# A change to a kernel

A Trainium2 kernel in Tile. Each change is traced through the code before it is run; then its result is given, and at the end why.

## The inputs

The reference program's inputs, by name, type and shape:

~~~text
x: float32 [2, 1024, 256]
cond_2048: float32 [2, 512]
cond_1024: float32 [2, 256]
mask_BxS_ik0: int32 [2, 1024]
mask_BxS_ff1: float32 [2, 1024]
L0_cond_ln_g: float32 [256]
L0_cond_ln_b: float32 [256]
L0_cond_ada_w: float32 [768, 512]
L0_cond_ada_b: float32 [768]
L0_cond_in_proj_w: float32 [1024, 256]
L0_cond_conv_w: float32 [512, 4]
L0_cond_conv_b: float32 [512]
L0_cond_x_proj_w: float32 [96, 512]
L0_cond_dt_proj_w: float32 [512, 64]
L0_cond_dt_proj_b: float32 [512]
L0_cond_A_log: float32 [512, 16]
L0_cond_D_param: float32 [512]
L0_cond_out_proj_w: float32 [256, 512]
L1_cond_norm1_g: float32 [256]
L1_cond_norm1_b: float32 [256]
L1_cond_norm2_g: float32 [256]
L1_cond_norm2_b: float32 [256]
L1_cond_Wx: float32 [512, 256]
L1_cond_bx: float32 [512]
L1_cond_Wz: float32 [512, 256]
L1_cond_bz: float32 [512]
L1_cond_Wf: float32 [256, 512]
L1_cond_bf: float32 [256]
L1_cond_Wada: float32 [768, 512]
L1_cond_bada: float32 [768]
L1_cond_Wc1: float32 [512, 512]
L1_cond_bc1: float32 [512]
L1_cond_Wc2: float32 [512, 512]
L1_cond_bc2: float32 [512]
L1_cond_Wdbc1: float32 [96, 512]
L1_cond_Wdt1: float32 [512, 64]
L1_cond_bdt1: float32 [512]
L1_cond_Alog1: float32 [512, 16]
L1_cond_Dp1: float32 [512]
L1_cond_Wdbc2: float32 [96, 512]
L1_cond_Wdt2: float32 [512, 64]
L1_cond_bdt2: float32 [512]
L1_cond_Alog2: float32 [512, 16]
L1_cond_Dp2: float32 [512]
L2_cond_norm_scale: float32 [256]
L2_cond_norm_bias: float32 [256]
L2_cond_Wq: float32 [256, 256]
L2_cond_bq: float32 [256]
L2_cond_Wk: float32 [256, 256]
L2_cond_bk: float32 [256]
L2_cond_Wv: float32 [256, 256]
L2_cond_bv: float32 [256]
L2_cond_film_emb_W: float32 [512, 512]
L2_cond_film_emb_b: float32 [512]
L2_cond_film_norm_scale: float32 [256]
L2_cond_film_norm_bias: float32 [256]
L2_cond_film_out_W: float32 [256, 256]
L2_cond_film_out_b: float32 [256]
L3_cond_norm_w: float32 [256]
L3_cond_norm_b: float32 [256]
L3_cond_q_w: float32 [256, 256]
L3_cond_q_b: float32 [256]
L3_cond_k_w: float32 [256, 256]
L3_cond_k_b: float32 [256]
L3_cond_v_w: float32 [256, 256]
L3_cond_v_b: float32 [256]
L3_cond_emb_w: float32 [512, 512]
L3_cond_emb_b: float32 [512]
L3_cond_sb_norm_w: float32 [256]
L3_cond_sb_norm_b: float32 [256]
L3_cond_out_w: float32 [256, 256]
L3_cond_out_b: float32 [256]
~~~

## The kernel

This version passes the check below. Parts that the changes do not touch are left out, as marked.

~~~python
from contextlib import ExitStack
import concourse.bass as bass
import concourse.tile as tile
from concourse import mybir
from concourse._compat import with_exitstack
from concourse.bass import ts
from concourse.bass_utils import run_bass_kernel_spmd
from concourse.masks import make_identity
F32 = mybir.dt.float32
I32 = mybir.dt.int32
AF = mybir.ActivationFunctionType
ALU = mybir.AluOpType
AX = mybir.AxisListType
B, T, D, DI, N, R = 2, 1024, 256, 512, 16, 64
H, DH = 16, 16
P = 128
NT = T // P
NS, DS = 4, 32
# ... lines 19 to 25 stand in the diff
    ("ln_g0", 2), ("ln_b0", 2), ("ada_b0", 4), ("conv_w", 16), ("conv_b", 4),
    ("dt_b0", 4), ("D0", 4), ("Alog0", 64),
    ("n2g", 2), ("n2b", 2), ("bx", 4), ("bz", 4), ("bc1", 4), ("bc2", 4),
    ("dt_b1", 4), ("dt_b2", 4), ("D1", 4), ("D2", 4), ("Alog1", 64), ("Alog2", 64),
    ("ng2", 2), ("nb2", 2), ("bk2", 2), ("emb_b2", 4), ("fg2", 2), ("fb2", 2),
    ("ng3", 2), ("nb3", 2), ("bq3", 4), ("bk3", 4), ("emb_b3", 4), ("fg3", 2), ("fb3", 2),
    ("mask3", 16),
):
    _COLS[_name] = (_NCOLS, _n)
    _NCOLS += _n
_ROWS = {n: i for i, n in enumerate(("bf1", "bq2", "bv2", "bo2", "bv3", "bo3"))}
@with_exitstack
def kernel_body(ctx: ExitStack, tc: tile.TileContext, a: dict, out: bass.AP):
# ... lines 39 to 58 stand in the diff
        return dram.tile(list(shape), F32, tag=name, name=name)
    work = [0]
    def mm(o, w, x, **kw):
        work[0] += x.shape[-1]
        nc.tensor.matmul(o, w, x, **kw)
    def flip(o, x):
        work[0] += P // 2
        nc.tensor.transpose(o, x, ident)
    cols = const.tile([P, _NCOLS], F32, tag="cols", name="cols")
    nc.sync.dma_start(cols, a["cols"])
    cT = const.tile([P, 4, B], F32, tag="cT", name="cT")
    nc.sync.dma_start(cT, a["condT"])
    mcol_i = const.tile([P, B * NT], I32, tag="mcol_i", name="mcol_i")
    nc.sync.dma_start(mcol_i, a["mask_i_cols"])
    ident = const.tile([P, P], F32, tag="ident", name="ident")
    make_identity(nc, ident)
# ... lines 75 to 80 left out
    blk = const.tile([P, P], F32, tag="blk", name="blk")
    nc.gpsimd.memset(blk, 1.0)
    blk3 = blk.rearrange("p (j i) -> p j i", i=DH)
    nc.gpsimd.affine_select(
        out=blk3, in_=blk3, compare_op=ALU.is_ge, fill=0.0, base=0,
        pattern=[[-DH, 8], [0, DH]], channel_multiplier=1,
    )
    nc.gpsimd.affine_select(
        out=blk3, in_=blk3, compare_op=ALU.is_ge, fill=0.0, base=DH - 1,
        pattern=[[DH, 8], [0, DH]], channel_multiplier=-1,
    )
    sel = const.tile([1, P], F32, tag="sel", name="sel")
# ... lines 93 to 98 left out
    def col(name, i=0, n=1):
        at, size = _COLS[name]
        assert i + n <= size
        return cols[:, at + i : at + i + n]
    def row(name):
        t = small.tile([1, D], F32, tag="row", name="row", bufs=1)
        nc.sync.dma_start(t, a["rows"][:, ts(_ROWS[name], D)])
        return t
# ... lines 107 to 112 left out
    sc = const.tile([P, 4, B], F32, tag="sc", name="sc")
    nc.scalar.activation(sc, cT, AF.Silu)
    def small_t(shape, tag, bufs=2):
        return small.tile(list(shape), F32, tag=tag, name=tag, bufs=bufs)
    def load_k(name, width):
        tiles = []
# ... lines 119 to 125 left out
        ps = bank()
# ... lines 127 to 139 left out
        ps = bank()
# ... lines 141 to 162 left out
    def cond_first():
        w = load_k("ada_w0", 2 * D)
        cond["aff0"] = affine(cond_cols(w, "ada_b0", 4), 2, 0, "ln_g0", "ln_b0", "aff0")
        def gates():
            scb = spread_cond()
            brow, w = abuf((1, D)), abuf((P, 4, D))
# ... lines 169 to 174 left out
            for b in range(B):
                cond["gate0"].append(
# ... lines 177 to 180 left out
    def cond_later():
        scb = spread_cond()
        brow = abuf((1, 3 * D))
        nc.sync.dma_start(brow, a["ada_row1"])
        w = load_k("ada_w1", 3 * D)
        g1 = abuf((P, 2, D))
        nc.sync.dma_start(g1[:, 0, :], a["norm1_g"].partition_broadcast(P))
        nc.sync.dma_start(g1[:, 1, :], a["norm1_b"].partition_broadcast(P))
        yield
        for b in range(B):
            o = cond_rows(w, scb, brow, 0, b, f"shift1_{b}")
            yield
# ... lines 193 to 199 stand in the diff
            nc.gpsimd.tensor_tensor(s, s, g1[:, 0, :], ALU.mult)
            cond["s1"].append(s)
            cond["o1"].append(o)
            yield
        for i in (2, 3):
            w = load_k(f"emb_w{i}", 2 * D)
            cond[f"aff{i}"] = affine(
# ... lines 207 to 215 stand in the diff
        nc.sync.dma_start(t, a[name])
        return t
    def positions(src, i):
        return src[ts(i, 512), :].rearrange("(t p) d -> p t d", p=P)
    def pipe(*pairs):
        last = None
# ... lines 222 to 227 stand in the diff
        yield
    def stats(src):
        mv = small_t((P, 4, 2), "mv", 4)
        for j in range(4):
            st = small_t((P, 6), "st", 4)
            nc.vector.bn_stats(st, src[:, j, :])
            nc.vector.bn_aggr(mv[:, j, :], st)
        return mv
    def root(mv):
        r = small_t((P, 4), "rstd", 4)
        nc.scalar.activation(r, mv[:, :, 1], AF.Ln, bias=eps)
        nc.scalar.activation(r, r, AF.Exp, scale=-0.5)
        return r
    def refine(mv, r):
        q = small_t((P, 4), "newt", 4)
        nc.vector.scalar_tensor_tensor(q, mv[:, :, 1], EPS, r, ALU.add, ALU.mult)
        nc.vector.tensor_tensor(q, q, r, ALU.mult)
        nc.vector.tensor_scalar(q, q, -0.5, 1.5, ALU.mult, ALU.add)
        nc.vector.tensor_tensor(r, r, q, ALU.mult)
        nc.vector.scalar_tensor_tensor(q, mv[:, :, 0], -1.0, r, ALU.mult, ALU.mult)
        return q
    def scaled(src, r, q):
        o = abuf((P, 4, D))
        for j in range(4):
            nc.scalar.activation(
                o[:, j, :], src[:, j, :], AF.Identity,
                bias=q[:, j : j + 1], scale=r[:, j : j + 1],
            )
        return o
    def normed(src, res):
        mvs = []
        for t in src:
            mvs.append(stats(t))
            yield
        rs = [root(mv) for mv in mvs]
        yield
        qs = [refine(mv, r) for mv, r in zip(mvs, rs)]
        yield
# ... lines 266 to 285 stand in the diff
        for k in range(n):
            mm(
                ps, w[:, k, wat + m * P : wat + (m + 1) * P], src[k][:, ts(ch, 512)],
# ... lines 289 to 297 stand in the diff
                res.append(abuf())
            kw = {} if bias is None else {"bias": bias(m)}
            nc.scalar.activation(res[-1][:, ts(ch, 512)], ps, AF.Identity, **kw)
        def leave(m):
            if func is AF.Silu:
                silu(res[-1])
            if to is not None:
                nc.sync.dma_start(to[ts(m, P), :], res[-1])
            if not keep:
                res.pop()
            if count is not None:
                count.append(m)
        ps = project(w, wat, src, 0, 0)
        yield
        for m in range(4):
            take(m, 0, ps)
            ps = project(w, wat, src, m, 1)
            yield
            take(m, 1, ps)
            if m < 3:
                ps = project(w, wat, src, m + 1, 0)
            if func is AF.Silu:
# ... lines 320 to 322 left out
    def by_position(w, src, t2, bias=None):
        ps = bank().rearrange("p (t d) -> p t d", t=2)
        n = len(src)
        for i in range(2):
            for k in range(n):
                mm(
                    ps[:, i, :], src[k][:, ts(2 * t2 + i, P)], w[:, k, :],
                    start=(k == 0), stop=(bias is None and k == n - 1),
                )
            if bias is not None:
                mm(ps[:, i, :], ones, bias, start=False, stop=True)
# ... lines 334 to 347 stand in the diff
        return t
    def ssm_inputs(key, u, w_xp, w_dt, dt_b, st):
        dbl = abuf((R + 2 * N, T))
        def low(ch):
            ps = bank()
            for k in range(4):
                mm(
                    ps[: R + 2 * N, :], w_xp[:, k, :], u[k][:, ts(ch, 512)],
# ... lines 356 to 358 left out
        def take(ch, ps):
            nc.scalar.copy(dbl[:, ts(ch, 512)], ps[: R + 2 * N, :])
        yield from pipe(*(
            (lambda ch=ch: low(ch), lambda ps, ch=ch: take(ch, ps)) for ch in range(2)
        ))
        st["bc"] = dbuf((2 * N, T), f"bc_{key}")
        nc.sync.dma_start(st["bc"], dbl[R : R + 2 * N, :])
        st["dt"] = dbuf((2, DI, T), f"dt_{key}")
        def high(d, ch):
            ps = bank()
            mm(ps, w_dt[:, ts(d, P)], dbl[:R, ts(ch, 512)], start=True, stop=True)
            return ps
        def parts(d, ch, ps, dt, dtu):
            nc.scalar.activation(dt[:, ts(ch, 512)], ps, AF.Abs, bias=col(dt_b, d))
            nc.scalar.activation(dtu[:, ts(ch, 512)], ps, AF.Relu, bias=col(dt_b, d))
        ps = high(0, 0)
        yield
        for d in range(4):
            dt, dtu = abuf(), abuf()
# ... lines 378 to 392 left out
    def layer0(b, st):
# ... lines 394 to 400 left out
        xn = [abuf() for _ in range(2)]
# ... lines 402 to 436 left out
    def layer1(b, x0, st1, st2):
        mz = []
        xn = []
# ... lines 440 to 448 left out
        def first():
            while not written[b]:
                yield 2 * T
            xt = [abuf((P, 4, D)) for _ in range(2)]
            for i in range(2):
                nc.sync.dma_start(xt[i], positions(x0, i))
            w_xz = weight("xz_w", 2, 2 * DI)
            st1["x"] = dbuf((T, D), f"x1{b}")
            yield 2 * T
            skip = []
            yield from normed(xt, skip)
            for v in skip:
                nc.vector.tensor_tensor(v, v, twice(cond["s1"][b], 4), ALU.mult)
                nc.gpsimd.tensor_tensor(v, v, twice(cond["o1"][b], 4), ALU.add)
                yield
            o = []
            yield from normed(skip, o)
            for i, v in enumerate(skip):
                nc.gpsimd.tensor_tensor(v, v, twice(cond["gate1"][b], 4), ALU.mult)
                nc.gpsimd.tensor_tensor(xt[i], xt[i], v, ALU.add)
                nc.sync.dma_start(positions(st1["x"], i), xt[i])
                yield
            xn.extend(abuf() for _ in range(2))
            yield from channels(
                o, xn, AF.Identity, lambda c: col("n2g", c), lambda c: col("n2b", c)
            )
            yield from projected(
                w_xz, DI, xn, AF.Identity, lambda m: col("bz", m), mz
            )
            st2["g"] = dbuf((DI, T), f"g1{b}")
            yield from projected(
                w_xz, 0, xn, AF.Silu, lambda m: col("bx", m), [], False, st2["g"], st2["gates"]
# ... lines 481 to 487 stand in the diff
            xr = small_t((P, 2, D), "xr")
            nc.sync.dma_start(xr, part(src, t2))
# ... lines 490 to 501 stand in the diff
    class Behind:
        def __init__(self):
            self.queue = []
            self.credit = 0
        def add(self, *steps):
            self.queue.extend(steps)
        def first(self, steps):
            self.queue.insert(0, steps)
        def step(self):
            while self.queue:
# ... lines 512 to 518 stand in the diff
        def slot(self, columns):
# ... lines 520 to 525 stand in the diff
                self.step()
    behind = Behind()
    class Scan:
        def __init__(self, key, nA, Dp, rev, gate, add=None):
            self.st = {"key": key, "have": [], "gates": []}
            self.nA, self.Dp, self.rev, self.gate, self.add = nA, Dp, rev, gate, add
            self.bc = [[None] * NK, [None] * NK]
            self.sp, self.ys, self.rest, self.res = {}, {}, {}, []
        def load_bc(self, k):
            for w in range(2):
                t = bcp.tile([P, T], F32, tag="bc", name="bc")
                at = w * N + k * NS
                nc.sync.dma_start(
                    t,
                    self.st["bc"][at : at + NS, :].unsqueeze(0).to_broadcast([DS, NS, T]),
                )
                self.bc[w][k] = t
        def load_spread(self, c, w):
            behind.until(lambda: len(self.st["have"]) > c // 4)
            t = spread.tile([P, T], F32, tag=f"sp{w}", name=f"sp{w}")
            nc.sync.dma_start(
                t,
                self.st["dt"][w, c * DS : (c + 1) * DS, :]
                .unsqueeze(1).to_broadcast([DS, NS, T]),
            )
            self.sp[c, w] = t
        def load_rest(self, d):
            srcs = {"u": self.st["u"]}
            if self.add is not None:
                srcs["y"] = self.add.st["y"]
# ... lines 556 to 566 left out
        def decay(self, c, k):
            dA = wide("dA")
            at = c * NK + k
# ... lines 570 to 575 left out
        def tile(self, c, k, dA, e):
            far = k % 2 == 1 and c % 2 == 0
            h = e if far else dA
            if self.rev:
                nc.vector.tensor_tensor_scan(
                    h[:, ::-1], dA[:, ::-1], e[:, ::-1], 0.0, ALU.mult, ALU.add
                )
            else:
                nc.vector.tensor_tensor_scan(h, dA, e, 0.0, ALU.mult, ALU.add)
            eng = nc.gpsimd if far else nc.vector
            eng.tensor_tensor(e, h, self.bc[1][k], ALU.mult)
# ... lines 587 to 599 left out
        def fold(self, d, cp, k, es):
            for ch in range(2):
                for j, e in enumerate(es):
                    at = (2 * cp + j) * DS
# ... lines 604 to 607 left out
        def finish(self, d):
            t = yp.tile([P, T], F32, tag="y", name="y")
            if self.gate:
                nc.vector.tensor_tensor(t, self.ys[d], self.rest[d]["g"], ALU.mult)
                self.res.append(t)
            else:
                if d == 0:
                    self.st["y"] = dbuf((DI, T), f"y_{self.st['key']}")
                nc.scalar.copy(t, self.ys[d])
                nc.sync.dma_start(self.st["y"][ts(d, P), :], t)
    def chain(scans, rates, after):
# ... lines 619 to 622 left out
        made = {"decay": {}, "inputs": {}}
        def ahead(n, kind):
# ... lines 625 to 632 left out
        def following(p):
            q = p - pairs[p][3] + NK
            if q < len(pairs):
                i, d, cp, _ = pairs[q]
# ... lines 637 to 650 left out
        for p, (i, d, cp, k) in enumerate(pairs):
# ... lines 652 to 662 left out
            ahead(2 * p + 2, "inputs")
            if k == 2 and nxt:
                nxt[0].load_spread(nxt[1] + 1, 1)
            ahead(2 * p + 1, "decay")
            if p:
                fold(p - 1)
            first = cp == 0 and k == 0
            ended = first and p and ((i, d - 1) if d else (i - 1, 3))
            if ended and not scans[ended[0]].gate:
                scans[ended[0]].finish(ended[1])
            behind.slot(rates[i])
            s.tile(4 * d + 2 * cp, k, made["decay"].pop(2 * p), made["inputs"][2 * p])
            if ended:
                if scans[ended[0]].gate:
                    scans[ended[0]].finish(ended[1])
# ... lines 678 to 681 left out
            ahead(2 * p + 2, "decay")
            if k == 2 and nxt:
                nxt[0].load_spread(nxt[1] + 1, 0)
            ahead(2 * p + 3, "inputs")
            behind.slot(rates[i])
            s.tile(4 * d + 2 * cp + 1, k, made["decay"].pop(2 * p + 1), made["inputs"][2 * p + 1])
            if final and i + 1 < len(scans):
                scans[i + 1].load_bc(k)
# ... lines 690 to 798 stand in the diff
                rq[:, ts(t2, 2), :].rearrange("p t h -> p (t h)").unsqueeze(2)
# ... lines 800 to 908 stand in the diff
        s20 = Scan("20", negA[2], "D2", True, True, s10)
        s11 = Scan("11", negA[1], "D1", False, False)
        s21 = Scan("21", negA[2], "D2", True, True, s11)
        p00, p01 = layer0(0, s00.st), layer0(1, s01.st)
        p10, p20 = layer1(0, x0[0], s10.st, s20.st)
        p11, p21 = layer1(1, x0[1], s11.st, s21.st)
        later = cond_later()
        def out0(b, y):
            yield from residual(
                y, weight("out_w0", 4, D), None, cond["gate0"][b], a["x"][b], x0[b]
            )
            written[b] = True
        def out1(b, x1, y):
            yield from residual(
                y, weight("f_w", 4, D), row("bf1"), cond["gate1"][b], x1, x2[b]
            )
        behind.add(p00)
# ... lines 926 to 931 stand in the diff
            [
                lambda: behind.first(out0(0, s00.res)),
# ... lines 934 to 958 stand in the diff
    def cols(v):
        return v.reshape(-1, P).T
    def cols2(v):
        return v.reshape(-1, P, v.shape[1]).transpose(1, 0, 2).reshape(P, -1)
    def states(v):
        o = v.reshape(DI // DS, DS, NK, NS).transpose(1, 3, 0, 2)
        return o.reshape(P, -1)
    def heads(v, const_at=None):
        o = np.zeros((*v.shape[:-1], H, 32), v.dtype)
        o[..., :DH] = v.reshape(*v.shape[:-1], H, DH)
        if const_at is not None:
            o[..., const_at] = 1.0
        return o.reshape(*v.shape[:-1], H * 32)
    by_name = {
# ... lines 973 to 983 left out
        "ng2": cols(f["L2_cond_norm_scale"]), "nb2": cols(f["L2_cond_norm_bias"]),
        "bk2": cols(f["L2_cond_bk"]), "emb_b2": cols(f["L2_cond_film_emb_b"]),
        "fg2": cols(f["L2_cond_film_norm_scale"]), "fb2": cols(f["L2_cond_film_norm_bias"]),
        "ng3": cols(f["L3_cond_norm_w"]), "nb3": cols(f["L3_cond_norm_b"]),
        "bq3": cols(heads(f["L3_cond_q_b"], 17)), "bk3": cols(heads(f["L3_cond_k_b"], 16)),
# ... lines 989 to 1035 left out
~~~

## The check

Each version is built for the chip and then run in the instruction-level simulator with its race detector on. The run must end, and the outputs must be finite and agree with the reference within bounds. A version can fail by a data race, a semaphore race, a deadlock, NaN or inf, wrong values, a read of memory that it has not written, or a refusal by the build. The simulator fills memory that was never written with NaN and refuses most reads of bytes that still belong to an earlier tile. Tile gives a tile its slot at its first write; tiles of one tag take their slots in the order in which the code first writes them, while other ready work may be reordered; a deadlock over slots is found when the kernel is built.

## Change 1, to the kernel above

~~~diff
--- before.py
+++ after.py
@@ -19,7 +19,8 @@
 NK = N // NS
 EPS = 1e-5
 NEG = -1e30
-RATES = (1350, 1250, 700, 950, 760, 800)
+RATES = (1350, 1250, 700, 950, 800, 1400)
+RATES3 = (520, 400)
 _COLS = {}
 _NCOLS = 0
 for _name, _n in (
@@ -39,20 +40,22 @@
     nc = tc.nc
     const = ctx.enter_context(tc.tile_pool(name="const", bufs=1))
     wp = ctx.enter_context(tc.tile_pool(name="wp", bufs=1))
-    act = ctx.enter_context(tc.tile_pool(name="act", bufs=13))
+    act = ctx.enter_context(tc.tile_pool(name="act", bufs=14))
     hbp = ctx.enter_context(tc.tile_pool(name="hbp", bufs=6))
     small = ctx.enter_context(tc.tile_pool(name="small", bufs=2))
     dram = ctx.enter_context(tc.tile_pool(name="dram", bufs=1, space=bass.MemoryType.DRAM))
-    psC = ctx.enter_context(tc.tile_pool(name="psC", bufs=2, space=bass.MemoryType.PSUM))
     home = [act]
     def abuf(shape=(P, T), dtype=F32):
         return home[0].tile(list(shape), dtype, tag="act", name="act_t")
-    wides = []
-    def wide(tag="wide"):
-        bufs = {"dA": 2, "ys": 1, "wide": 3}[tag]
-        return wides[-1].tile([P, T], F32, tag=tag, name=f"{tag}_t", bufs=bufs)
-    def bank():
-        return psC.tile([P, 512], F32, tag="bank", name="bank_t")
+    psum = []
+    def wide(tag):
+        bufs = {"dA": 2, "ys": 1}[tag]
+        return psum[-1].tile([P, T], F32, tag=tag, name=f"{tag}_t", bufs=bufs)
+    def bank(tag=None):
+        tag = tag or mode["bank"]
+        return psum[-1].tile([P, 512], F32, tag=tag, name=f"{tag}_t", bufs=banks[tag])
+    banks = {"bank": 2, "av": 1, "sc": 6}
+    mode = {"bank": "bank", "part": False, "least": 640}
     def hb():
         return hbp.tile([P, T], F32, tag="hb", name="hb_t")
     def dbuf(shape, name):
@@ -193,7 +196,7 @@
             s = cond_rows(w, scb, brow, D, b, f"scale1_{b}")
             yield
             cond["gate1"].append(cond_rows(w, scb, brow, 2 * D, b, f"gate1_{b}"))
-            t = small_t((P, D), "t")
+            t = small_t((P, 2, D), "t2", 1)[:, 0, :]
             nc.gpsimd.tensor_scalar(s, s, 1.0, None, ALU.add)
             nc.gpsimd.tensor_tensor(t, s, g1[:, 1, :], ALU.mult)
             nc.gpsimd.tensor_tensor(o, o, t, ALU.add)
@@ -207,9 +210,11 @@
                 cond_cols(w, f"emb_b{i}", 4), 0, 2, f"fg{i}", f"fb{i}", f"aff{i}"
             )
             yield
-    def weight(name, k, width):
+    def weight(name, k, width, at=0):
         t = wp.tile([P, k, width], F32, tag=f"w{k * width}", name=f"w_{name}")
-        nc.sync.dma_start(t, a[name].rearrange("(k p) m -> p k m", p=P))
+        nc.sync.dma_start(
+            t, a[name].rearrange("(k p) m -> p k m", p=P)[:, :, at : at + width]
+        )
         return t
     def weight64(name):
         t = wp.tile([R, DI], F32, tag="dt", name=f"w_{name}")
@@ -222,6 +227,8 @@
         for make, use in pairs:
             if last is not None:
                 last[0](last[1])
+                if mode["part"]:
+                    yield
             last = (use, make())
             yield
         last[0](last[1])
@@ -266,20 +273,28 @@
         for t, r, q in zip(src, rs, qs):
             res.append(scaled(t, r, q))
             yield
-    def channels(src, dst, func, scale, bias):
+    def silu(t):
+        nc.scalar.activation(t, t, AF.Silu)
+        nc.scalar.preload_act_table_set("natural_log_exp_and_others")
+    def channels(src, dst, func, scale, bias, halves=(0, 1)):
         def turn(i, c):
             ps = bank()
             for j in range(4):
-                flip(ps[:, ts(j, P)], src[i][:, j, ts(c, P)])
+                flip(ps[:, ts(j, P)], src[halves.index(i)][:, j, ts(c, P)])
             return ps
         def take(i, c, ps):
             nc.scalar.activation(
-                dst[c][:, ts(i, 512)], ps, func, bias=bias(c), scale=scale(c)
-            )
-        return pipe(*(
+                dst[c][:, ts(i, 512)], ps, AF.Identity, bias=bias(c), scale=scale(c)
+            )
+        yield from pipe(*(
             (lambda i=i, c=c: turn(i, c), lambda ps, i=i, c=c: take(i, c, ps))
-            for i in range(2) for c in range(2)
+            for i in halves for c in range(2)
         ))
+        if func is AF.Silu:
+            done = slice(512 * halves[0], 512 * halves[-1] + 512)
+            nc.scalar.activation(dst[0][:, done], dst[0][:, done], func)
+            silu(dst[1][:, done])
+            yield
     def project(w, wat, src, m, ch):
         ps = bank()
         n = len(src)
@@ -289,9 +304,6 @@
                 start=(k == 0), stop=(k == n - 1),
             )
         return ps
-    def silu(t):
-        nc.scalar.activation(t, t, AF.Silu)
-        nc.scalar.preload_act_table_set("natural_log_exp_and_others")
     def projected(w, wat, src, func, bias, res, keep=True, to=None, count=None):
         def take(m, ch, ps):
             if ch == 0:
@@ -334,14 +346,6 @@
         return ps
     def twice(v, n=2):
         return v.unsqueeze(1).to_broadcast([P, n, D])
-    def heads4(w, src):
-        pair = [wide() for _ in range(2)]
-        for j in range(4):
-            r = slice(32 * j, 32 * j + 32)
-            nc.tensor.matmul(
-                pair[j // 2][:, ts(j % 2, 512)], w(r), src(r), start=True, stop=True
-            )
-        return pair
     def diag(v, name):
         t = small_t((P, P), name, 1 if name != "dgD" else 2)
         nc.gpsimd.tensor_scalar(t, ident, v, None, ALU.mult)
@@ -481,7 +485,7 @@
             )
             yield from one_way(1, st1)
         return first(), one_way(2, st2)
-    def residual(y, w, bias, gate, src, dst):
+    def residual(y, w, bias, gate, src, dst, t2s=range(NT // 2)):
         def part(v, t2):
             return v[ts(t2, 2 * P), :].rearrange("(t p) d -> p t d", p=P)
         def make(t2):
@@ -490,12 +494,15 @@
             return xr, by_position(w, y, t2, bias)
         def use(t2, v):
             xr, ps = v
-            t = small_t((P, 2, D), "t2")
-            nc.vector.tensor_tensor(t, ps, twice(gate), ALU.mult)
-            nc.gpsimd.tensor_tensor(xr, xr, t, ALU.add)
+            if gate is None:
+                nc.vector.tensor_tensor(xr, xr, ps, ALU.add)
+            else:
+                t = small_t((P, 2, D), "t2", 1)
+                nc.vector.tensor_tensor(t, ps, twice(gate), ALU.mult)
+                nc.gpsimd.tensor_tensor(xr, xr, t, ALU.add)
             nc.sync.dma_start(part(dst, t2), xr)
         return pipe(*(
-            (lambda t2=t2: make(t2), lambda v, t2=t2: use(t2, v)) for t2 in range(NT // 2)
+            (lambda t2=t2: make(t2), lambda v, t2=t2: use(t2, v)) for t2 in t2s
         ))
     x0 = [dbuf((T, D), f"x0{b}") for b in range(B)]
     written = [False] * B
@@ -512,7 +519,7 @@
                 at = work[0]
                 try:
                     least = next(self.queue[0])
-                    return max(work[0] - at, least or 640)
+                    return max(work[0] - at, least or mode["least"])
                 except StopIteration:
                     self.queue.pop(0)
             return 0
@@ -520,6 +527,9 @@
             self.credit = min(self.credit + columns, 2 * T)
             while self.queue and self.credit > 0:
                 self.credit -= self.step()
+        def finish(self, steps):
+            while any(steps is q for q in self.queue):
+                self.step()
         def until(self, done):
             while not done():
                 assert self.queue
@@ -690,109 +700,133 @@
         fold(len(pairs) - 1)
         scans[-1].finish(3)
         after[-1]()
-    def run(steps):
-        for _ in steps:
-            pass
-    def stylize(b, xb, y, aff, w_o, bias, last):
+    def stylize(b, y, aff, w_o, bias, src, dst, halves=(0, 1)):
         s, o = cond[aff]
+        yn = []
+        yield from normed(y, yn)
+        y.clear()
         hT = [abuf() for _ in range(2)]
-        yn = []
-        run(normed(y, yn))
-        run(channels(
-            yn, hT, AF.Silu, lambda c: s[:, c, b : b + 1], lambda c: o[:, c, b : b + 1]
-        ))
-        for t2 in range(NT // 2):
-            ps = by_position(w_o, hT, t2, bias)
-            xs = xb[t2 // 2][:, ts(t2 % 2, 2), :]
-            nc.vector.tensor_tensor(xs, xs, ps, ALU.add)
-            if last:
-                nc.sync.dma_start(
-                    out[b, ts(t2, 2 * P), :].rearrange("(t p) d -> p t d", p=P), xs
-                )
-    def normed_channels(xb, g, bias):
-        xn = [abuf() for _ in range(2)]
+        yield from channels(
+            yn, hT, AF.Silu, lambda c: s[:, c, b : b + 1], lambda c: o[:, c, b : b + 1], halves
+        )
+        yield from residual(
+            hT, w_o, bias, None, src, dst, range(2 * halves[0], 2 * halves[-1] + 2)
+        )
+    def normed_channels(src, g, bias, xn):
+        xb = [abuf((P, 4, D)) for _ in range(2)]
+        for i in range(2):
+            nc.sync.dma_start(xb[i], positions(src, i))
+        yield 2 * T
         o = []
-        run(normed(xb, o))
-        run(channels(o, xn, AF.Identity, lambda c: col(g, c), lambda c: col(bias, c)))
-        return xn
-    def layer2(b, xb, w2):
-        xn = normed_channels(xb, "ng2", "nb2")
-        mneg_i = abuf((P, T), I32)
+        yield from normed(xb, o)
+        xn.extend(abuf() for _ in range(2))
+        yield from channels(o, xn, AF.Identity, lambda c: col(g, c), lambda c: col(bias, c))
+    def layer2(b, src, dst):
+        w2 = weight("w2", 2, 4 * D)
+        xn = []
+        yield from normed_channels(src, "ng2", "nb2", xn)
+        mneg_i, mneg = abuf((P, T), I32), abuf()
         nc.sync.dma_start(mneg_i, a["mask_i"][b].partition_broadcast(P))
-        mneg = abuf()
+        yield 2 * T
         nc.vector.tensor_scalar(mneg, mneg_i, 1.0, NEG, ALU.is_equal, ALU.mult)
         kp = [abuf((P, 4, D)) for _ in range(2)]
         for c in range(2):
             kT = abuf()
-            for ch in range(2):
+            def masked(ch, ps):
                 nc.vector.scalar_tensor_tensor(
-                    kT[:, ts(ch, 512)], project(w2, D, xn, c, ch), col("bk2", c),
-                    mneg[:, ts(ch, 512)], ALU.add, ALU.add,
-                )
-            mx = small.tile([P, 1], F32, tag="kmx", name="kmx")
+                    kT[:, ts(ch, 512)], ps, col("bk2", c), mneg[:, ts(ch, 512)],
+                    ALU.add, ALU.add,
+                )
+            yield from pipe(*(
+                (lambda ch=ch: project(w2, D, xn, c, ch), lambda ps, ch=ch: masked(ch, ps))
+                for ch in range(2)
+            ))
+            mx = small_t((P, 1), "kmx")
             nc.vector.tensor_reduce(mx, kT, AX.X, ALU.max, negate=True)
-            sm = small.tile([P, 1], F32, tag="ksm", name="ksm")
+            yield
+            sm = small_t((P, 1), "ksm")
             nc.scalar.activation(kT, kT, AF.Exp, bias=mx, accum_out=sm)
+            yield
             nc.vector.reciprocal(sm, sm)
             nc.vector.tensor_scalar(kT, kT, sm, None, ALU.mult)
-            for i in range(2):
+            yield
+            def turned(i):
                 ps = bank()
                 for j in range(4):
-                    nc.tensor.transpose(ps[:, ts(j, P)], kT[:, ts(4 * i + j, P)], ident)
-                nc.scalar.copy(
-                    kp[i][:, :, ts(c, P)], ps.rearrange("p (t d) -> p t d", t=4)
-                )
+                    flip(ps[:, ts(j, P)], kT[:, ts(4 * i + j, P)])
+                return ps
+            def put(i, ps):
+                nc.scalar.copy(kp[i][:, :, ts(c, P)], ps.rearrange("p (t d) -> p t d", t=4))
+            yield from pipe(*(
+                (lambda i=i: turned(i), lambda ps, i=i: put(i, ps)) for i in range(2)
+            ))
         r_bv2 = row("bv2")
         vp = [abuf((P, 4, D)) for _ in range(2)]
-        for t2 in range(NT // 2):
-            ps = by_position(w2[:, :, 2 * D : 3 * D], xn, t2, r_bv2)
+        def kept(t2, ps):
             for i in range(2):
                 t = 2 * t2 + i
                 nc.vector.tensor_scalar(
                     vp[t // 4][:, t % 4, :], ps[:, i, :],
                     keep[:, b * NT + t : b * NT + t + 1], None, ALU.mult,
                 )
+        yield from pipe(*(
+            (lambda t2=t2: by_position(w2[:, :, 2 * D : 3 * D], xn, t2, r_bv2),
+             lambda ps, t2=t2: kept(t2, ps))
+            for t2 in range(NT // 2)
+        ))
         r_bq2 = row("bq2")
         qT = [abuf() for _ in range(2)]
-        rq = small.tile([P, NT, H], F32, tag="rq", name="rq")
+        rq = small.tile([P, NT, H], F32, tag="rq", name="rq", bufs=1)
         for t2 in range(NT // 2):
             ps = by_position(w2[:, :, 0:D], xn, t2, r_bq2)
+            yield
             pv = ps.rearrange("p t (h e) -> p (t h) e", e=DH)
-            mx = small.tile([P, 2 * H], F32, tag="qmx", name="qmx")
+            mx = small_t((P, 2 * H), "qmx")
             nc.vector.tensor_reduce(mx, pv, AX.X, ALU.max)
-            q = small.tile([P, 2, D], F32, tag="t2", name="t2")
+            q = small_t((P, 2, D), "t2", 1)
             qv = q.rearrange("p t (h e) -> p (t h) e", e=DH)
             nc.vector.tensor_tensor(
                 qv, pv, mx.unsqueeze(2).to_broadcast([P, 2 * H, DH]), ALU.subtract
             )
+            yield
             nc.scalar.activation(q, q, AF.Exp)
+            yield
+            ps = bank()
+            for c in range(2):
+                for i in range(2):
+                    flip(ps[:, ts(2 * c + i, P)], q[:, i, ts(c, P)])
             rv = rq[:, ts(t2, 2), :].rearrange("p t h -> p (t h)")
             nc.vector.tensor_reduce(rv, qv, AX.X, ALU.add)
             nc.vector.reciprocal(rv, rv)
-            ps = bank()
-            for c in range(2):
-                for i in range(2):
-                    nc.tensor.transpose(ps[:, ts(2 * c + i, P)], q[:, i, ts(c, P)], ident)
+            yield
             for c in range(2):
                 nc.scalar.copy(qT[c][:, ts(t2, 256)], ps[:, ts(c, 256)])
-        at = small.tile([P, 2, P], F32, tag="at", name="at")
-        for c in range(2):
+            yield
+        at = small.tile([P, 2, P], F32, tag="at", name="at", bufs=1)
+        def inner(c):
             ps = bank()
             for t in range(NT):
-                nc.tensor.matmul(
+                mm(
                     ps[:, :P], vp[t // 4][:, t % 4, ts(c, P)], kp[t // 4][:, t % 4, ts(c, P)],
                     start=(t == 0), stop=(t == NT - 1),
                 )
-            nc.vector.tensor_tensor(at[:, c, :], ps[:, :P], blk, ALU.mult)
+            return ps
+        yield from pipe(*(
+            (lambda c=c: inner(c),
+             lambda ps, c=c: nc.vector.tensor_tensor(at[:, c, :], ps[:, :P], blk, ALU.mult))
+            for c in range(2)
+        ))
         y = [abuf((P, 4, D)) for _ in range(2)]
-        for t2 in range(NT // 2):
+        def outer(t2):
             ps = bank()
             for i in range(2):
                 for c in range(2):
-                    nc.tensor.matmul(
+                    mm(
                         ps[:, ts(2 * i + c, P)], qT[c][:, ts(2 * t2 + i, P)], at[:, c, :],
                         start=True, stop=True,
                     )
+            return ps
+        def divided(t2, ps):
             nc.vector.tensor_tensor(
                 y[t2 // 2][:, ts(t2 % 2, 2), :].rearrange("p t (h e) -> p (t h) e", e=DH),
                 ps.rearrange("p (h e) -> p h e", e=DH),
@@ -800,109 +834,194 @@
                 .to_broadcast([P, 2 * H, DH]),
                 ALU.mult,
             )
-        stylize(b, xb, y, "aff2", w2[:, :, 3 * D :], row("bo2"), False)
-    def layer3(b, xb, w_qk, w_vo):
-        xn = normed_channels(xb, "ng3", "nb3")
+        yield from pipe(*(
+            (lambda t2=t2: outer(t2), lambda ps, t2=t2: divided(t2, ps))
+            for t2 in range(NT // 2)
+        ))
+        yield from stylize(b, y, "aff2", w2[:, :, 3 * D :], row("bo2"), src, dst)
+    def layer3(b, src, st):
+        xn = []
+        w_qk, w_v = weight("qk_w3", 2, 2 * DI), weight("vo_w3", 2, D)
+        yield from normed_channels(src, "ng3", "nb3", xn)
         mrow = abuf((1, T))
         nc.sync.dma_start(mrow, a["mask_f"][b : b + 1, :])
-        nc.vector.tensor_scalar(mrow, mrow, 1.0, 1e6, ALU.subtract, ALU.mult)
         r_bv3 = row("bv3")
-        va = []
-        for t2 in range(NT // 2):
+        def masked(t2, ps):
             v = abuf((P, 2, H, 32))
             nc.gpsimd.memset(v, 0.0)
             nc.gpsimd.memset(v[:, :, :, DH : DH + 1], 1.0)
-            ps = by_position(w_vo[:, :, 0:D], xn, t2, r_bv3)
             for i in range(2):
                 nc.vector.tensor_scalar(
                     v[:, i, :, 0:DH], ps[:, i, :].rearrange("p (h e) -> p h e", e=DH),
                     col("mask3", b * NT + 2 * t2 + i), None, ALU.mult,
                 )
-            va.append(v)
-        ya = []
+            st["v"].append(v)
+        yield from pipe(*(
+            (lambda t2=t2: by_position(w_v, xn, t2, r_bv3),
+             lambda ps, t2=t2: masked(t2, ps))
+            for t2 in range(NT // 2)
+        ))
+        nc.vector.tensor_scalar(mrow, mrow, 1.0, 1e6, ALU.subtract, ALU.mult)
+        def keys(g, ch):
+            ps = bank()
+            for k in range(2):
+                mm(
+                    ps, w_qk[:, k, 512 + g * P : 512 + (g + 1) * P], xn[k][:, ts(ch, 512)],
+                    start=(k == 0), stop=False,
+                )
+            mm(ps, sel, mrow[:, ts(ch, 512)], start=False, stop=True)
+            return ps
         for g in range(4):
             qa, ka = abuf(), abuf()
-            for ch in range(2):
-                nc.scalar.activation(
-                    qa[:, ts(ch, 512)], project(w_qk, 0, xn, g, ch), AF.Identity,
-                    bias=col("bq3", g),
-                )
-                ps = bank()
-                for k in range(2):
-                    nc.tensor.matmul(
-                        ps, w_qk[:, k, 512 + g * P : 512 + (g + 1) * P], xn[k][:, ts(ch, 512)],
-                        start=(k == 0), stop=False,
-                    )
-                nc.tensor.matmul(ps, sel, mrow[:, ts(ch, 512)], start=False, stop=True)
-                nc.scalar.activation(
-                    ka[:, ts(ch, 512)], ps, AF.Identity, bias=col("bk3", g)
-                )
-            mx = abuf((P, NT, P))
-            nc.gpsimd.memset(mx, 0.0)
-            mh = small.tile([P, NT, 2, 4], F32, tag="mh", name="mh")
-            for t in range(NT):
-                for ch in range(2):
-                    pair = heads4(lambda r: qa[r, ts(t, P)], lambda r: ka[r, ts(ch, 512)])
-                    for i in range(2):
-                        nc.vector.tensor_reduce(
-                            mh[:, t, ch, ts(i, 2)],
-                            pair[i].rearrange("p (j k) -> p j k", j=2), AX.X, ALU.max,
-                        )
-            nc.vector.tensor_tensor(
-                mx.rearrange("p t (j i) -> p t j i", i=32)[:, :, :, DH],
-                mh[:, :, 0, :], mh[:, :, 1, :], ALU.max,
-            )
-            for ch in range(2):
-                ps = bank()
-                for t in range(4):
-                    nc.tensor.transpose(ps[:, ts(t, P)], mx[:, 4 * ch + t, :], ident)
-                nc.vector.tensor_tensor(
-                    qa[:, ts(ch, 512)], qa[:, ts(ch, 512)], ps, ALU.subtract
-                )
-            def scores(step):
-                ch, t = divmod(step, NT)
-                return heads4(lambda r: ka[r, ts(t, P)], lambda r: qa[r, ts(ch, 512)])
-            yg = abuf()
-            ahead = scores(0)
-            for step in range(2 * NT):
-                ch, t = divmod(step, NT)
-                if t == 0:
-                    av = bank()
-                es = [hb() for _ in range(2)]
-                for e, ps in zip(es, ahead):
-                    nc.scalar.activation(e, ps, AF.Exp)
-                if step + 1 < 2 * NT:
-                    ahead = scores(step + 1)
-                for j in range(4):
-                    nc.tensor.matmul(
-                        av[32 * j : 32 * j + 32, :],
-                        va[t // 2][:, t % 2, 4 * g + j, :], es[j // 2][:, ts(j % 2, 512)],
-                        start=(t == 0), stop=(t == NT - 1),
-                    )
-                if t == NT - 1:
-                    nc.vector.tensor_copy(yg[:, ts(ch, 512)], av)
-            ya.append(yg)
-        y = [abuf((P, 4, D)) for _ in range(2)]
-        for t in range(NT):
+            def put(o, ch, bias, ps):
+                nc.scalar.activation(o[:, ts(ch, 512)], ps, AF.Identity, bias=bias)
+            yield from pipe(
+                *((lambda ch=ch: project(w_qk, 0, xn, g, ch),
+                   lambda ps, ch=ch: put(qa, ch, col("bq3", g), ps)) for ch in range(2)),
+                *((lambda ch=ch: keys(g, ch),
+                   lambda ps, ch=ch: put(ka, ch, col("bk3", g), ps)) for ch in range(2)),
+            )
+            st["qk"].append((qa, ka))
+            yield
+    def last(b, st, src, i):
+        w_o = weight("vo_w3", 2, D, D)
+        y = [abuf((P, 4, D))]
+        def turn(t):
             ps = bank()
             for g in range(4):
-                nc.tensor.transpose(ps[:, ts(g, P)], ya[g][:, ts(t, P)], ident)
+                flip(ps[:, ts(g, P)], st["y"][g][:, ts(t, P)])
+            return ps
+        def divide(t, ps):
             pv = ps.rearrange("p (h e) -> p h e", e=32)
-            rs = small.tile([P, H, 1], F32, tag="rs", name="rs")
+            rs = small_t((P, H, 1), "rs")
             nc.vector.reciprocal(rs, pv[:, :, DH : DH + 1])
             nc.vector.tensor_tensor(
-                y[t // 4][:, t % 4, :].rearrange("p (h e) -> p h e", e=DH),
+                y[0][:, t % 4, :].rearrange("p (h e) -> p h e", e=DH),
                 pv[:, :, 0:DH], rs.to_broadcast([P, H, DH]), ALU.mult,
             )
-        stylize(b, xb, y, "aff3", w_vo[:, :, D:], row("bo3"), True)
+        yield from pipe(*(
+            (lambda t=t: turn(t), lambda ps, t=t: divide(t, ps))
+            for t in range(4 * i, 4 * i + 4)
+        ))
+        yield from stylize(b, y, "aff3", w_o, row("bo3"), src, out[b], (i,))
+    def attention(sts, done):
+        groups = [(b, g) for b in range(B) for g in range(4)]
+        mx, mh = {}, {}
+        def qk(n):
+            b, g = groups[n]
+            behind.until(lambda: len(sts[b]["qk"]) > g)
+            return sts[b]["qk"][g]
+        def score(n, step, j, top):
+            qa, ka = qk(n)
+            r = slice(32 * j, 32 * j + 32)
+            at, wide_at = divmod(step, 2) if top else divmod(step, NT)[::-1]
+            w, x = (qa, ka) if top else (ka, qa)
+            ps = bank("sc")
+            nc.tensor.matmul(
+                ps, w[r, ts(at, P)], x[r, ts(wide_at, 512)], start=True, stop=True
+            )
+            return ps
+        def top(n, step, j, ps):
+            t, ch = divmod(step, 2)
+            if n not in mh:
+                mh[n] = small.tile([P, NT, 2, 4], F32, tag="mh", name="mh", bufs=2)
+            nc.vector.tensor_reduce(mh[n][:, t, ch, j : j + 1], ps, AX.X, ALU.max)
+        def maxima(n, half):
+            h = slice(4 * half, 4 * half + 4)
+            nc.vector.tensor_tensor(
+                tops.rearrange("p t (j i) -> p t j i", i=32)[:, :, :, DH],
+                mh[n][:, h, 0, :], mh[n][:, h, 1, :], ALU.max,
+            )
+            yield
+            ps = bank("sc")
+            for t in range(4):
+                flip(ps[:, ts(t, P)], tops[:, t, :])
+            yield
+            qa = qk(n)[0]
+            nc.vector.tensor_tensor(
+                qa[:, ts(half, 512)], qa[:, ts(half, 512)], ps, ALU.subtract
+            )
+            yield
+        tops = abuf((P, 4, P))
+        nc.gpsimd.memset(tops, 0.0)
+        def sums(n, step, es):
+            b, g = groups[n]
+            ch, t = divmod(step, NT)
+            if t == 0:
+                sums.av = bank("av")
+            for j in range(4):
+                nc.tensor.matmul(
+                    sums.av[32 * j : 32 * j + 32, :],
+                    sts[b]["v"][t // 2][:, t % 2, 4 * g + j, :], es[j // 2][:, ts(j % 2, 512)],
+                    start=(t == 0), stop=(t == NT - 1),
+                )
+            if t == NT - 1:
+                if ch == 0:
+                    sts[b]["y"].append(abuf())
+                nc.vector.tensor_copy(sts[b]["y"][-1][:, ts(ch, 512)], sums.av)
+        late = None
+        half1 = None
+        for n in range(-1, len(groups)):
+            has_e, has_m = n >= 0, n + 1 < len(groups)
+            rate = RATES3[max(n, 0) // 4]
+            half0 = None
+            for step in range(2 * NT):
+                if half1 is not None:
+                    next(half1)
+                if step == 9 and has_m:
+                    half0 = maxima(n + 1, 0)
+                if half0 is not None and step < 12:
+                    next(half0)
+                es = [hb() for _ in range(2)] if has_e else None
+                for part in range(2):
+                    e = [2 * part, 2 * part + 1]
+                    m = [2 - 2 * part, 3 - 2 * part]
+                    if not has_m:
+                        e, m = (range(4), []) if part == 0 else ([], [])
+                    if not has_e:
+                        e, m = ([], range(4)) if part == 0 else ([], [])
+                    made = []
+                    for i in range(4):
+                        for js, kind in ((e, False), (m, True)):
+                            if i < len(js):
+                                ps = score(n + 1 if kind else n, step, js[i], kind)
+                                made.append((kind, js[i], ps))
+                    for kind, j, ps in made:
+                        if kind:
+                            top(n + 1, step, j, ps)
+                        else:
+                            nc.scalar.activation(
+                                es[j // 2][:, ts(j % 2, 512)], ps, AF.Exp
+                            )
+                    if part == 0 and late is not None:
+                        sums(*late)
+                        if late[0] % 4 == 3 and late[1] == NT - 1:
+                            done(late[0] // 4, 0)
+                        late = None
+                    behind.slot(rate)
+                if has_e:
+                    late = (n, step, es)
+                if step == 2:
+                    half1 = None
+            if has_m:
+                half1 = maxima(n + 1, 1)
+            if n in (3, 7):
+                sums(*late)
+                late = None
+                done(n // 4, 1)
+        mode.update(bank="sc", part=False)
+        while behind.queue:
+            behind.step()
     x2 = [dbuf((T, D), f"x2{b}") for b in range(B)]
+    x3 = [dbuf((T, D), f"x3{b}") for b in range(B)]
+    ctx.enter_context(tc.manual_schedule())
+    sts = [{"v": [], "qk": [], "y": []} for _ in range(B)]
     with ExitStack() as s:
-        s.enter_context(tc.manual_schedule())
         bcp, spread, fin, yp = [
             s.enter_context(tc.tile_pool(name=n, bufs=k))
             for n, k in (("bcp", 8), ("spread", 3), ("fin", 1), ("yp", 4))
         ]
-        wides.append(s.enter_context(tc.tile_pool(name="psS", bufs=1, space=bass.MemoryType.PSUM)))
+        psum.append(s.enter_context(tc.tile_pool(name="psS", bufs=1, space=bass.MemoryType.PSUM)))
         s00 = Scan("00", negA[0], "D0", False, True)
         s01 = Scan("01", negA[0], "D0", False, True)
         s10 = Scan("10", negA[1], "D1", False, False)
@@ -926,6 +1045,7 @@
         for _ in range(7):
             behind.step()
         behind.add(cond_first(), p01, later, p10, p20, p11, p21)
+        front = [layer2(0, x2[0], x3[0]), layer3(0, x3[0], sts[0])]
         chain(
             [s00, s01, s10, s20, s11, s21],
             RATES,
@@ -934,25 +1054,22 @@
                 lambda: behind.first(out0(1, s01.res)),
                 lambda: None,
                 lambda: behind.first(out1(0, s10.st["x"], s20.res)),
+                lambda: behind.add(*front),
                 lambda: None,
-                lambda: behind.first(out1(1, s11.st["x"], s21.res)),
             ],
         )
-        while behind.queue:
-            behind.step()
+        behind.until(lambda: len(sts[0]["qk"]) == 3)
+        steps = out1(1, s11.st["x"], s21.res)
+        behind.first(steps)
+        behind.finish(steps)
     home[0] = ctx.enter_context(tc.tile_pool(name="act2", bufs=20))
-    wides.append(ctx.enter_context(tc.tile_pool(name="psA", bufs=3, space=bass.MemoryType.PSUM)))
-    w2 = weight("w2", 2, 4 * D)
-    xb = []
-    for b in range(B):
-        xb.append([abuf((P, 4, D)) for _ in range(2)])
-        for i in range(2):
-            nc.sync.dma_start(xb[b][i], positions(x2[b], i))
-        layer2(b, xb[b], w2)
-    w_qk = weight("qk_w3", 2, 2 * DI)
-    w_vo = weight("vo_w3", 2, 2 * D)
-    for b in range(B):
-        layer3(b, xb[b], w_qk, w_vo)
+    psum.append(ctx.enter_context(tc.tile_pool(name="psA", bufs=1, space=bass.MemoryType.PSUM)))
+    banks["bank"] = 1
+    mode.update(part=True, least=320)
+    def done(b, half):
+        behind.add(last(b, sts[b], x3[b], half))
+    behind.add(layer2(1, x2[1], x3[1]), layer3(1, x3[1], sts[1]))
+    attention(sts, done)
 def _layout(i):
     import numpy as np
     f = {k: np.asarray(v) for k, v in i.items()}
~~~

### Trace

1. Hunks in order.
- `RATES`, `RATES3`: how many columns of background work each slot buys.
- `act` goes from 13 to 14 bufs. `psC` is removed, and `bank()`/`wide()` draw from `psum[-1]`, with `banks` giving slots per tag.
- `t` becomes a view of `t2`, with one buf. `weight` gains `at`.
- `pipe` gains an extra yield under `mode["part"]`. `channels` gains `halves`, and `silu` moves up. `heads4` goes.
- `residual` gains a no-gate form and `t2s`. `Behind` gains `least` and `finish`.
- `stylize`, `layer2` and `layer3` become generators. `last` and `attention` are new; `x3` is new DRAM.
- `manual_schedule` now covers everything.
- `front` is queued at the start of scan `s21`, after its first tile. Afterwards `home` becomes `act2` (20 bufs) and PSUM becomes `psA`.

2. PSUM banks. In the scan phase, `dA` takes 2 slots of 4 KiB (4 banks), `ys` 2 banks and `bank` 2, which is 8. In `psA`, `bank` 1, `av` 1 and `sc` 6 make 8. Each matmul writes at most 512 fp32, one bank, which is what the Trainium skill's PSUM page allows. Exact fit.

3. Do `act` slots suffice for layer3(0)? Through g=2 it holds `xn` 2, `mrow` 1, `v` 4 and `qk` 6, which is 13 of 14. A fourth pair would make 15, but `behind.until(lambda: len(sts[0]["qk"]) == 3)` stops first, and `out1` takes no `abuf`. Could the count already be 4, so that the condition of `until` is never met? `front` costs about 67,700 columns for layer2 at `least` 640, plus 9088+6784 and 6400 per group. Three groups come to about 102,800. Scan `s21` offers 64 slots of 1400, or 89,600. The stop is therefore hit. The g=3 pair of batch 0 is then created after `home[0]` changes, so it sits in `act2`.

4. Maxima. `half0` is made at step 9 and advanced at 9, 10 and 11; `mh` rows t=0..3 are written by step 7 (t=step//2). The subtraction at step 11 changes `qa` columns 0..511, while the top scores after it use t=5, 6 and 7. `half1` runs at steps 0..2 of the next group, and columns 512.. are first read by exp scores at step 8. The order holds.

5. One `bank` slot in `psA`. Under `part`, `pipe` calls the use, yields, then makes the next, so one bank is live at a time. In the q loop the first `ps` is last read by the subtraction, before the second `bank()`. It closes, but a new `project` cannot write until the previous use has been done by its engine. This matters in step 8.

6. Do 20 `act2` slots suffice during `attention`? The queue is: rest of layer3(0), layer2(1), layer3(1), then `last`. `sts[0]["y"]` tiles are read only in `last`, which is queued after all of layer3(1). The possible live set when layer3(1) writes its g=3 `qa` is:
- `tops` 1
- batch 0 `y` 4 (the fourth is copied at n=3 step 8)
- batch 0 g=3 `qa`,`ka` 2, until n=3 step 15 has scored
- `xn` 2, `mrow` 1, `v` 4
- batch 1 `qk` g=0..2, 6

That is 20, and the new `qa` is number 21. Whether this coincides depends on pacing.

7. Pacing, with `least` 320 and part yields.
- One g: two projects of 1024, two `keys` of 1536, four uses of 320, one last yield of 320, total 6720.
- layer2: 6528 + 2048 + 9856 + 7424 + 11264 + 2688 + 3328 + 1920 + 2880 + 7424 = 55,360.
- layer3 before its groups: 6528 + 7424 = 13,952.

So batch 1 g=0 ends at 6720 + 55,360 + 13,952 + 6720 = 82,752. Each n up to 3 gives 32 slots of 520 = 16,640. By the end of n=2 that is 66,560, less any debt from the scan. It lands in layer3(1)'s 320-column steps (64,128 onward), so the debt carried on is under 320.

At n=3 step 0, the top score for group 4 calls `behind.until(lambda: len(sts[b]["qk"]) > g)`, which jumps to 82,752 without charging credit. From there g=1 and g=2 cost 13,440, and the first g=3 project ends at 14,464. Its use, the first write of the new `qa`, runs once 520·m exceeds 14,464 plus debt: m = 28 or 29. That is step 13 part 1 or step 14 part 0. The fourth `y` came at step 8. Batch 0's g=3 pair is still needed for steps 14 and 15. All 20 slots are therefore taken.

8. Can the wait end? The new `qa` write is `nc.scalar.activation(o[:, ts(ch, 512)], ps, ...)` on ScalarE, and it waits for a slot. `xn`, `mrow`, `v` and `qk` g=0..2 have later readers, `y` waits for `last`, and `tops` is used to the end. Only batch 0's g=3 pair can go, after TensorE has issued `w[r, ts(at, P)], x[r, ts(wide_at, 512)]` for step 15.

In code order the next project (ch 1) comes when 520·m exceeds 14,784 plus debt, so m = 29 or 30, no later than step 14 part 1. It needs the single `bank` slot, which the blocked ScalarE use still has to read. TensorE stops there, before step 15's scores. Even without this, `sums(*late)` at step 15 part 0 needs step 14's exps, at least one of which lies behind the blocked activation if m=28. So ScalarE waits for TensorE, and TensorE for ScalarE.

9. Is code order kept? `ctx.enter_context(tc.manual_schedule())` is now entered before everything; its name says the code fixes the order, but the body is not printed. The PSUM page states that ScalarE's queue is strict FIFO and that TensorE's matmuls start in program order, so only the builder could move exps ahead. If it did, and also moved step 15's scores ahead of the project on TensorE, the slot would be freed and the cycle would vanish.

10. Remaining places. In `layer2` and `layer3`, weight tag `w2048` (one buf) passes through `w2`, `qk_w3`, `w2`, `qk_w3`, and the sequential queue never overlaps them. `w512` passes from `w_v` to `w_o` after layer3(1) ends. `x2[1]` is written by `behind.finish(steps)` before layer2(1) is queued. The matmul operands at partitions 32·j agree for `w` and `x`. `exp` sees `qa` with its maximum subtracted. In SBUF, 14+20+6 tiles of 4 KiB are 160 KiB after the scan pools close, against 56+24+32+24+16 plus `fin` during the scan; the rest is unprinted in part.

11. Weighing. Values, PSUM use and the maxima order hold. The one fault found is the slot cycle in `act2`: 21 live tiles for 20 slots in group n=3, with ScalarE and TensorE each waiting on the other, which the builder should find. The doubt is whether the schedule mode keeps code order. The forecast is a deadlock found at build.

Verdict before the run: it deadlocks (chance of passing: 30 in 100).

### Result

The version deadlocked.

~~~text
DeadlockException: Deadlock detected!
Tile w_w2_6950 (needed by I-6951, InstDMACopy from kernel.py::215) is waiting for a slot of tag 'w2048' of pool 'wp' (bufs=1); all of that tag's slots are held by w_qk_w3_6438.
Tile act_t_6845 (needed by I-6920, InstActivation from kernel.py::877) is waiting for a slot of tag 'act' of pool 'act' (bufs=14); all of that tag's slots are held by act_t_6549, act_t_6550, act_t_6591, act_t_6612, act_t_6630, act_t_6652, act_t_6672, act_t_6688, act_t_6689, act_t_6732, act_t_6733, act_t_6752, act_t_6753, act_t_6844.
Tile bank_t_6921 (needed by I-6922, InstMatmult from kernel.py::66) is waiting for a slot of tag 'bank' of pool 'psA' (bufs=1); all of that tag's slots are held by bank_t_6904.
If the tiles on a line above must be live at the same time, raise bufs= for their tag or give some of them another tag.
  line 1149, in kernel: with tile.TileContext(nc) as tc:
~~~

## Trying a fix

All 14 `act` slots go to batch 0's `layer3`: `xn` 2, `mrow` 1, `v` 4, three `qk` pairs, and fourth `qa` `act_t_6844`. Its `ka`, `act_t_6845`, blocks I-6920; the `psA` bank and `w2048` waits follow. Against step 3, the change's `finish` creates that pair before `home[0]` moves: on exhausting `out1`, `step()` pops it and advances `layer3`. A repair must drain only `steps`; more `act` slots would leave that extra step.

Moving the pair exposes step 7's `act2` count, 21 for 20: at 520, n=3 buys 16640 columns, past the 14464 preceding the new `qa` write. At 420 it buys 13440, delaying that write until batch 0's last pair is scored, without more SBUF.

~~~diff
--- before.py
+++ after.py
@@ -21,5 +21,5 @@
 NEG = -1e30
 RATES = (1350, 1250, 700, 950, 800, 1400)
-RATES3 = (520, 400)
+RATES3 = (420, 400)
 _COLS = {}
 _NCOLS = 0
@@ -529,6 +529,7 @@
                 self.credit -= self.step()
         def finish(self, steps):
-            while any(steps is q for q in self.queue):
-                self.step()
+            for _ in steps:
+                pass
+            self.queue.remove(steps)
         def until(self, done):
             while not done():
~~~

Draining `out1` alone leaves `layer3` suspended with 13 `act` tiles; its fourth pair then starts in `act2`. At 420, 20 `act2` tiles are live through n=3 and the next `qa` comes in n=4, after a pair is free. During n=4, `last` reaches 20 again, since `yn` is freed before the second `hT` write. No memory is added. The exact fit and unrun attention code remain risks. Chance of passing: 73 in 100.

The patched version passed the check.

The run confirms that the two hunks together pass; it was not run on a chip. By the code, draining `out1` alone removes the reported fault. The need for 420 rests on the count. "A repair must drain only `steps`" is too strict: 15 `act` slots would hold `xn` 2, `mrow` 1, `v` 4 and four pairs, but this was not tried, and the printed lines do not show whether SBUF has room. "20 `act2` tiles are live through n=3" is false: by that pacing 20 is reached from about step 13. Up to n=3 each slot buys less background work, so by step 7's count, leaving out debt, the jump at n=3 grows from 16,192 to 28,992 columns, and the slot order still rests on pacing.

## Why change 1 failed

The deciding rule comes from the code: `step` does not stop at a generator's end while another generator is queued; it pops and advances the next. Before the change the same pop did no harm: no attention-layer generator stood in the queue, `while behind.queue:` emptied it, and `home[0]` moved only afterwards. Draining `out1` with its own `for` loop keeps `layer3` suspended after its third pair until `home[0]` has moved.

On a chip. The build stops while the instructions are being ordered, so no program exists and nothing reaches a chip.

The trace in hindsight. The outcome was reached by a wrong cause: batch 1's last pair in `act2`, where the message names batch 0's in `act`.

Step 3 decided it: "The g=3 pair of batch 0 is then created after `home[0]` changes" is false; the last `finish` step creates it before.

Step 6, "That is 20, and the new `qa` is number 21", is therefore false for the failing version: without that pair the list is 1+4+2+1+4+6 = 18, so `qa` is 19 and `ka` 20, which fits. Step 7's "All 20 slots are therefore taken" falls with it, and its 82,752 is 1024 too high there, because the last `finish` step already ran the first project of batch 0's g=3.

Step 8, "Only batch 0's g=3 pair can go", fails with it, since that pair holds no `act2` slot. Step 11's "21 live tiles for 20 slots" repeats the false count. Steps 1 and 9 also overstate `manual_schedule`: the loads of `cols`, `cT` and the other constants are issued before it is entered, which does not bear on the result.

Step 9's doubt about reordering is settled only for the cycle that the message reports: nothing dissolved it. With the drain loop alone, the counts of steps 6 and 7 would apply (not run); the patched version lowers the rate so that the new `qa` comes after batch 0's last scores.

To carry over. When a change drains one generator from a shared queue and then switches the pool that later allocations use, follow the step function at the generator's end: if it pops and goes on, any tile that the next generator makes in that step comes from the old pool, so recount that pool with that one extra step.
